# A change to a kernel

A Trainium2 kernel in Tile for eight cores. Each change is traced through the code before it is run; then its result is given, and at the end why.

## The reference

~~~python
import numpy as np
import jax
import jax.numpy as jnp
def _softmax(x, axis=-1):
    return jax.nn.softmax(x, axis=axis)
def _gelu(x):
    return jax.nn.gelu(x, approximate=True)
def _silu(x):
    return jax.nn.silu(x)
def _sigmoid(x):
    return jax.nn.sigmoid(x)
def _layernorm(x, axis=-1, eps=1e-05):
    m = jnp.mean(x, axis=axis, keepdims=True)
    v = jnp.var(x, axis=axis, keepdims=True)
    return (x - m) / jnp.sqrt(v + eps)
def _scatter_add(tgt, idx, src, axis=0):
    return tgt.at[idx].add(src)
def _segment_sum(src, seg, n):
    return jax.ops.segment_sum(src, seg, n)
kernel_name = 'mk_seq_preln_d1_jaxref_r4_5ad24f'
def setup_float32(seed: int=0):
    np.random.seed(seed)
    _w = jnp.asarray
    def _L0_attn_setup():
        import jax, jax.numpy as jnp
        import numpy as np
        EMB = 256
        HEADS = 16
        key = jax.random.key(0)
        ks = jax.random.split(key, 6)
        s = 1.0 / np.sqrt(EMB)
        x = jax.random.normal(ks[0], (2, 512, EMB), dtype=jnp.float32)
        Wk = jax.random.normal(ks[1], (EMB, EMB), dtype=jnp.float32) * s
        Wq = jax.random.normal(ks[2], (EMB, EMB), dtype=jnp.float32) * s
        Wv = jax.random.normal(ks[3], (EMB, EMB), dtype=jnp.float32) * s
        Wo = jax.random.normal(ks[4], (EMB, EMB), dtype=jnp.float32) * s
        bo = jax.random.normal(ks[5], (EMB,), dtype=jnp.float32) * s
        return {'x': x, 'Wk': Wk, 'Wq': Wq, 'Wv': Wv, 'Wo': Wo, 'bo': bo}
    _L0_attn_in = _L0_attn_setup()
    def _L0_ffn_setup():
        import jax, jax.numpy as jnp
        import numpy as np
        B, T, D = (4, 512, 256)
        H, DH, E, SEL = (8, 64, 5, 2)
        def _topk_mask(logits, k):
            _, idx = jax.lax.top_k(logits, k)
            return jnp.sum(jax.nn.one_hot(idx, logits.shape[-1], dtype=logits.dtype), axis=-2)
        key = jax.random.key(0)
        ks = jax.random.split(key, 7)
        s = 0.02
        x = jax.random.normal(ks[0], (B, T, D), dtype=jnp.float32)
        Wq = jax.random.normal(ks[1], (D, H * DH), dtype=jnp.float32) * s
        Wk = jax.random.normal(ks[2], (D, H * DH), dtype=jnp.float32) * s
        Ws = jax.random.normal(ks[3], (D, H * E), dtype=jnp.float32) * s
        Wd = jax.random.normal(ks[4], (D, H * E), dtype=jnp.float32) * s
        Wv = jax.random.normal(ks[5], (E, D, DH), dtype=jnp.float32) * s
        Wo = jax.random.normal(ks[6], (E, DH, D), dtype=jnp.float32) * s
        return {'x': x, 'Wq': Wq, 'Wk': Wk, 'Ws': Ws, 'Wd': Wd, 'Wv': Wv, 'Wo': Wo}
    _L0_ffn_in = _L0_ffn_setup()
    _d = {'L0_attn_x': _L0_attn_in['x'], 'L0_attn_Wk': _L0_attn_in['Wk'], 'L0_attn_Wq': _L0_attn_in['Wq'], 'L0_attn_Wv': _L0_attn_in['Wv'], 'L0_attn_Wo': _L0_attn_in['Wo'], 'L0_attn_bo': _L0_attn_in['bo'], 'L0_ffn_Wq': _L0_ffn_in['Wq'], 'L0_ffn_Wk': _L0_ffn_in['Wk'], 'L0_ffn_Ws': _L0_ffn_in['Ws'], 'L0_ffn_Wd': _L0_ffn_in['Wd'], 'L0_ffn_Wv': _L0_ffn_in['Wv'], 'L0_ffn_Wo': _L0_ffn_in['Wo']}
    _x0 = _d['L0_attn_x']
    _d['L0_attn_x'] = jax.random.normal(jax.random.fold_in(jax.random.key(0), 1), (32, 512, 256), dtype=_x0.dtype)
    del _x0
    return _d
def reference_float32(L0_attn_x, L0_attn_Wk, L0_attn_Wq, L0_attn_Wv, L0_attn_Wo, L0_attn_bo, L0_ffn_Wq, L0_ffn_Wk, L0_ffn_Ws, L0_ffn_Wd, L0_ffn_Wv, L0_ffn_Wo):
    def _L0_attn_ref(x, Wk, Wq, Wv, Wo, bo):
        import jax, jax.numpy as jnp
        import numpy as np
        EMB = 256
        HEADS = 16
        b, seq, emb = x.shape
        h = HEADS
        hd = emb // h
        k = (x @ Wk.T).reshape(b, seq, h, hd).transpose(0, 2, 1, 3)
        q = (x @ Wq.T).reshape(b, seq, h, hd).transpose(0, 2, 1, 3)
        v = (x @ Wv.T).reshape(b, seq, h, hd).transpose(0, 2, 1, 3)
        scores = jnp.einsum('bhqd,bhkd->bhqk', q, k) / jnp.sqrt(jnp.float32(emb))
        attn = jax.nn.softmax(scores, axis=-1)
        out = jnp.einsum('bhqk,bhkd->bhqd', attn, v)
        out = out.transpose(0, 2, 1, 3).reshape(b, seq, emb)
        return out @ Wo.T + bo
    def _L0_ffn_ref(x, Wq, Wk, Ws, Wd, Wv, Wo):
        import jax, jax.numpy as jnp
        import numpy as np
        B, T, D = (4, 512, 256)
        H, DH, E, SEL = (8, 64, 5, 2)
        def _topk_mask(logits, k):
            _, idx = jax.lax.top_k(logits, k)
            return jnp.sum(jax.nn.one_hot(idx, logits.shape[-1], dtype=logits.dtype), axis=-2)
        e, d, dh = Wv.shape
        h = Wq.shape[1] // dh
        b, t, _ = x.shape
        scale = dh ** (-0.5)
        q = (x @ Wq).reshape(b, t, h, dh).transpose(0, 2, 1, 3)
        k = (x @ Wk).reshape(b, t, h, dh).transpose(0, 2, 1, 3)
        gl_v = (x @ Ws).reshape(b, t, h, e)
        wv = _topk_mask(gl_v, SEL) * jax.nn.sigmoid(gl_v)
        xv = jnp.einsum('btd,edk->btek', x, Wv)
        v = jnp.einsum('bthe,btek->bhtk', wv, xv)
        scores = jnp.einsum('bhid,bhjd->bhij', q * scale, k)
        probs = jax.nn.softmax(scores, axis=-1)
        attn = jnp.einsum('bhij,bhjd->bihd', probs, v)
        gl_o = (x @ Wd).reshape(b, t, h, e)
        mask_o = _topk_mask(gl_o, SEL)
        out = jnp.einsum('bthe,bthk,ekd->btd', mask_o, attn, Wo)
        return out
    x = L0_attn_x
    x = x + _L0_attn_ref(_layernorm(x, axis=-1), L0_attn_Wk, L0_attn_Wq, L0_attn_Wv, L0_attn_Wo, L0_attn_bo)
    x = x + _L0_ffn_ref(_layernorm(x, axis=-1), L0_ffn_Wq, L0_ffn_Wk, L0_ffn_Ws, L0_ffn_Wd, L0_ffn_Wv, L0_ffn_Wo)
    return x
_drawn_inputs = setup_float32
def setup_float32(seed=0):
    import zlib
    import numpy as np
    out = dict(_drawn_inputs(seed))
    spreads = {}
    factors = {'L0_attn_Wk': 2.908,
     'L0_attn_Wq': 2.859,
     'L0_ffn_Wq': 8.0,
     'L0_ffn_Wk': 8.0,
     'L0_ffn_Ws': 6.204,
     'L0_ffn_Wd': 5.668,
     'L0_ffn_Wv': 2.857,
     'L0_ffn_Wo': 2.765}
    for name, (base, spread) in spreads.items():
        noise = np.random.default_rng([zlib.crc32(name.encode()), seed]).standard_normal(out[name].shape)
        drawn = base * np.exp(spread * noise) if base else spread * noise
        out[name] = jnp.asarray(drawn.astype(out[name].dtype))
    for name, factor in factors.items():
        out[name] = (out[name] * factor).astype(out[name].dtype)
    return out
def setup_inputs():
    return {k: jnp.asarray(v).astype(jnp.bfloat16) for k, v in setup_float32(0).items()}
def reference(**inputs):
    out = reference_float32(**{k: v.astype(jnp.float32) for k, v in inputs.items()})
    return jax.tree.map(lambda v: v.astype(jnp.bfloat16), out)
~~~

## The kernel

This version passes the check below.

~~~python
import concourse.tile as tile
import concourse.bass as bass
from concourse import mybir
from concourse.masks import make_identity
dt = mybir.dt
A = mybir.AluOpType
F = mybir.ActivationFunctionType
AX = mybir.AxisListType
BF = dt.bfloat16
FP = dt.float32
HF = dt.float16
NB = 4
def input_shard_spec():
    return {"L0_attn_x": (("core_a", "core_b", "hbm"), None, None)}
def kernel(tc, ins, outs):
    nc = tc.nc
    x = ins["L0_attn_x"]
    out = outs[0]
    eps_ln = 1e-5
    from contextlib import ExitStack
    with ExitStack() as es:
        cst = es.enter_context(tc.sbuf_pool(name="cst", bufs=1))
        b2 = es.enter_context(tc.sbuf_pool(name="b2", bufs=2))
        b3 = es.enter_context(tc.sbuf_pool(name="b3", bufs=3))
        pp = es.enter_context(tc.sbuf_pool(name="pp", bufs=6))
        psS = es.enter_context(tc.psum_pool(name="psS", bufs=3))
        psM = es.enter_context(tc.psum_pool(name="psM", bufs=2))
        xt = [cst.tile([128, 4, 256], BF, name=f"x{b}") for b in range(NB)]
        for b in range(1):
            nc.sync.dma_start(out=xt[b][:], in_=x[b].rearrange("(p t) d -> p t d", t=4))
        ident = cst.tile([128, 128], BF, name="ident")
        make_identity(nc, ident[:])
        identh = cst.tile([128, 128], HF, name="identh")
        nc.vector.tensor_copy(identh[:], ident[:])
        wnat = {}
        for i, n in enumerate(["Wk", "Wq", "Wv", "Wo"]):
            wnat[n] = cst.tile([128, 2, 256], BF, name=f"nat{n}")
            eng = nc.scalar if i % 2 == 0 else nc.sync
            eng.dma_start(out=wnat[n][:], in_=ins["L0_attn_" + n][:].rearrange("(c p) i -> p c i", p=128))
        for b in range(1, NB):
            nc.sync.dma_start(out=xt[b][:], in_=x[b].rearrange("(p t) d -> p t d", t=4))
        bo = cst.tile([128, 256], BF, name="bo")
        nc.gpsimd.memset(bo[:], 0.0)
        nc.sync.dma_start(out=bo[0:1, :], in_=ins["L0_attn_bo"][:].unsqueeze(0))
        ones0 = cst.tile([128, 128], BF, name="ones0")
        nc.gpsimd.memset(ones0[:], 0.0)
        nc.gpsimd.memset(ones0[0:1, :], 1.0)
        wq2 = cst.tile([128, 2, 512], BF, name="wq2")
        nc.sync.dma_start(out=wq2[:], in_=ins["L0_ffn_Wq"][:].rearrange("(c p) n -> p c n", p=128))
        wk2 = cst.tile([128, 2, 512], BF, name="wk2")
        nc.sync.dma_start(out=wk2[:], in_=ins["L0_ffn_Wk"][:].rearrange("(c p) n -> p c n", p=128))
        wvg = cst.tile([128, 2, 400], BF, name="wvg")
        for c in range(2):
            nc.sync.dma_start(out=wvg[:, c, 0:320].rearrange("p (e k) -> p e k", e=5),
                              in_=ins["L0_ffn_Wv"][:, 128 * c:128 * c + 128, :].rearrange("e p k -> p e k"))
        nc.sync.dma_start(out=wvg[:, :, 320:360], in_=ins["L0_ffn_Ws"][:].rearrange("(c p) n -> p c n", p=128))
        nc.sync.dma_start(out=wvg[:, :, 360:400], in_=ins["L0_ffn_Wd"][:].rearrange("(c p) n -> p c n", p=128))
        wo2 = cst.tile([128, 3, 256], BF, name="wo2")
        nc.gpsimd.memset(wo2[:, 2, :], 0.0)
        wo2f = ins["L0_ffn_Wo"][:].rearrange("e k d -> (e k) d")
        nc.sync.dma_start(out=wo2[:, 0:2, :], in_=wo2f[0:256, :].rearrange("(c p) d -> p c d", p=128))
        nc.sync.dma_start(out=wo2[0:64, 2, :], in_=wo2f[256:320, :])
        mhalf = cst.tile([128, 4], FP, name="mhalf")
        nc.gpsimd.memset(mhalf[:], -0.5)
        V1 = [cst.tile([128, 4, 16, 18], HF, name=f"V1_{i}") for i in range(2)]
        V2 = [cst.tile([128, 4, 8, 66], HF, name=f"V2_{i}") for i in range(2)]
        U = [cst.tile([128, 4, 384], HF, name=f"U_{i}") for i in range(2)]
        for i in range(2):
            nc.gpsimd.memset(V1[i][:], 1.0)
            nc.gpsimd.memset(V2[i][:], 1.0)
            nc.gpsimd.memset(U[i][:], 0.0)
        R1 = cst.tile([128, NB, 64], FP, name="R1")
        R2 = cst.tile([128, NB, 32], FP, name="R2")
        wT = {}
        for n in ["Wk", "Wq", "Wv", "Wo"]:
            tp = psM.tile([128, 2, 256], BF, name="m")
            for c in range(2):
                for k in range(2):
                    nc.tensor.transpose(tp[:, k, 128 * c:128 * c + 128], wnat[n][:, c, 128 * k:128 * k + 128], ident[:])
            if n == "Wk":
                for par in range(2):
                    t = cst.tile([128, 2, 256], BF, name=f"wTk{par}")
                    nc.vector.memset(t[:], 0.0)
                    v = lambda a: a.rearrange("p c (s two d) -> p (c s) two d", two=2, d=16)[:, :, par, :]
                    nc.vector.tensor_copy(v(t[:]), v(tp[:]))
                    wT[f"Wk{par}"] = t
            else:
                t = cst.tile([128, 2, 256], BF, name=f"wT{n}")
                nc.vector.tensor_copy(t[:], tp[:])
                wT[n] = t
        st = [dict() for _ in range(NB)]
        def layernorm_T(src, b, which):
            bs = b3.tile([128, 4, 6], FP, name="bs")
            mv = b3.tile([128, 4, 2], FP, name="mv")
            for t in range(4):
                nc.vector.bn_stats(bs[:, t, :], src[:, t, :])
                nc.vector.bn_aggr(mv[:, t, :], bs[:, t, :])
            ve = b3.tile([128, 4], FP, name="ve")
            nc.vector.tensor_scalar(ve[:], mv[:, :, 1], eps_ln, None, A.add)
            rs = b3.tile([128, 4], FP, name="rs")
            nc.gpsimd.tensor_tensor(rs[:], ve[:], mhalf[:], A.pow)
            nm = b3.tile([128, 4], FP, name="nm")
            nc.vector.scalar_tensor_tensor(nm[:], mv[:, :, 0], -1.0, rs[:], A.mult, A.mult)
            xn = b2.tile([128, 4, 256], HF, name="xn")
            for t in range(4):
                nc.gpsimd.tensor_scalar(xn[:, t, :], src[:, t, :], rs[:, t:t + 1], nm[:, t:t + 1], A.mult, A.add)
            tp = psM.tile([128, 2, 512], HF, name="m")
            for k in range(2):
                for t in range(4):
                    nc.tensor.transpose(tp[:, k, 128 * t:128 * t + 128], xn[:, t, 128 * k:128 * k + 128], identh[:])
            xT = b2.tile([128, 2, 512], HF, name=f"xT{which}")
            nc.vector.tensor_copy(xT[:], tp[:])
            return xT
        def prep1(b):
            xT = layernorm_T(xt[b], b, 1)
            qT = b2.tile([128, 2, 512], HF, name="q1T")
            kT = b2.tile([128, 2, 2, 512], HF, name="k1T")
            for c in range(2):
                for par in range(2):
                    ps = psM.tile([128, 512], FP, name="m")
                    for k in range(2):
                        nc.tensor.matmul(ps[:], wT[f"Wk{par}"][:, k, 128 * c:128 * c + 128], xT[:, k, :], start=(k == 0), stop=(k == 1))
                    nc.vector.tensor_copy(kT[:, c, par, :], ps[:])
                ps = psM.tile([128, 512], FP, name="m")
                for k in range(2):
                    nc.tensor.matmul(ps[:], wT["Wq"][:, k, 128 * c:128 * c + 128], xT[:, k, :], start=(k == 0), stop=(k == 1))
                nc.vector.tensor_copy(qT[:, c, :], ps[:])
            for tpair in range(2):
                ps = psM.tile([128, 2, 256], FP, name="m")
                for j in range(2):
                    t = 2 * tpair + j
                    for k in range(2):
                        nc.tensor.matmul(ps[:, j, :], xT[:, k, 128 * t:128 * t + 128], wT["Wv"][:, k, :], start=(k == 0), stop=(k == 1))
                nc.vector.tensor_copy(V1[b % 2][:, 2 * tpair:2 * tpair + 2, :, 0:16], ps[:].rearrange("p t (h d) -> p t h d", d=16))
            st[b].update(q1=qT, k1=kT)
        def attn1(b):
            qT, kT = st[b]["q1"], st[b]["k1"]
            O1 = b2.tile([128, 4, 256], HF, name="O1")
            for c in range(2):
                for par in range(2):
                    acc = None
                    for qt in range(4):
                        S = [psS.tile([128, 2, 4, 128], FP, name="S") for _ in range(2)]
                        for kt in range(4):
                            for s in range(4):
                                nc.tensor.matmul(S[s // 2][:, s % 2, kt, :], kT[32 * s:32 * s + 32, c, par, 128 * kt:128 * kt + 128],
                                                 qT[32 * s:32 * s + 32, c, 128 * qt:128 * qt + 128], start=True, stop=True)
                        P = []
                        for i in range(2):
                            p = pp.tile([128, 2, 4, 128], BF, name="P")
                            nc.scalar.activation(p[:], S[i][:], F.Exp, scale=1.0 / 16.0)
                            P.append(p)
                        if qt % 2 == 0:
                            acc = psM.tile([128, 2, 4, 17], FP, name="m")
                        for s in range(4):
                            h = 8 * c + 2 * s + par
                            for kt in range(4):
                                nc.tensor.matmul(acc[:, qt % 2, s, :], P[s // 2][:, s % 2, kt, :], V1[b % 2][:, kt, h, 0:17],
                                                 start=(kt == 0), stop=(kt == 3))
                        if qt % 2 == 1:
                            o = ((c * 2 + par) * 2 + qt // 2) * 8
                            r = R1[:, b, o:o + 8].rearrange("p (t s) -> p t s", t=2)
                            nc.vector.reciprocal(r, acc[:, :, :, 16])
                            dst = O1[:, qt - 1:qt + 1, 128 * c:128 * c + 128].rearrange("p t (s two d) -> p t s two d", two=2, d=16)[:, :, :, par, :]
                            nc.vector.tensor_tensor(dst, acc[:, :, :, 0:16], r.unsqueeze(3).broadcast_to([128, 2, 4, 16]), A.mult)
            st[b]["O1"] = O1
        def mid(b):
            O1 = st[b]["O1"]
            tp = psM.tile([128, 2, 512], HF, name="m")
            for k in range(2):
                for t in range(4):
                    nc.tensor.transpose(tp[:, k, 128 * t:128 * t + 128], O1[:, t, 128 * k:128 * k + 128], identh[:])
            oT = b2.tile([128, 2, 512], HF, name="oT")
            nc.vector.tensor_copy(oT[:], tp[:])
            x2 = b3.tile([128, 4, 256], FP, name="x2")
            for tpair in range(2):
                ps = psM.tile([128, 2, 256], FP, name="m")
                for j in range(2):
                    t = 2 * tpair + j
                    for k in range(2):
                        nc.tensor.matmul(ps[:, j, :], oT[:, k, 128 * t:128 * t + 128], wT["Wo"][:, k, :], start=(k == 0), stop=False)
                    nc.tensor.matmul(ps[:, j, :], ones0[:], bo[:], start=False, stop=True)
                nc.vector.tensor_tensor(x2[:, 2 * tpair:2 * tpair + 2, :], ps[:], xt[b][:, 2 * tpair:2 * tpair + 2, :], A.add)
            st[b]["x2"] = x2
            xT = layernorm_T(x2, b, 2)
            xv = b2.tile([128, 4, 320], HF, name="xv")
            gl = b2.tile([128, 4, 16, 5], FP, name="gl")
            for t in range(4):
                ps = psM.tile([128, 400], FP, name="m")
                for k in range(2):
                    nc.tensor.matmul(ps[:], xT[:, k, 128 * t:128 * t + 128], wvg[:, k, :], start=(k == 0), stop=(k == 1))
                nc.vector.tensor_scalar(xv[:, t, :], ps[:, 0:320], 0.5, None, A.mult)
                nc.vector.tensor_copy(gl[:, t, :, :], ps[:, 320:400].rearrange("p (g e) -> p g e", e=5))
            glf = gl[:].rearrange("p t g e -> p (t g) e")
            th = b2.tile([128, 4, 40], FP, name="th")
            nc.scalar.activation(th[:], gl[:, :, 0:8, :], F.Tanh, scale=0.5)
            m1 = b2.tile([128, 64], FP, name="m1")
            nc.vector.tensor_reduce(m1[:], glf, AX.X, A.max)
            eq = b2.tile([128, 64, 5], FP, name="eq")
            m1b = m1[:].unsqueeze(2).broadcast_to([128, 64, 5])
            nc.vector.tensor_tensor(eq[:], glf, m1b, A.is_equal)
            nc.vector.scalar_tensor_tensor(eq[:], eq[:], -1e30, glf, A.mult, A.add)
            nc.vector.tensor_reduce(m1[:], eq[:], AX.X, A.max)
            msk = b2.tile([128, 4, 80], HF, name="msk")
            nc.vector.tensor_tensor(msk[:].rearrange("p t (g e) -> p (t g) e", e=5), glf, m1b, A.is_ge)
            wv = b2.tile([128, 4, 40, 2], HF, name="wv")
            mo = b2.tile([128, 4, 40, 2], HF, name="mo")
            for t in range(4):
                nc.vector.scalar_tensor_tensor(wv[:, t, :, :], th[:, t, :].unsqueeze(2).broadcast_to([128, 40, 2]), 1.0,
                                               msk[:, t, 0:40].unsqueeze(2).broadcast_to([128, 40, 2]), A.add, A.mult)
            nc.vector.tensor_copy(mo[:], msk[:, :, 40:80].unsqueeze(3).broadcast_to([128, 4, 40, 2]))
            st[b]["mo"] = mo
            q2 = b2.tile([128, 4, 512], HF, name="q2")
            k2 = b2.tile([128, 4, 512], HF, name="k2")
            for p in range(4):
                for w, d in ((wq2, q2), (wk2, k2)):
                    ps = psM.tile([128, 512], FP, name="m")
                    for k in range(2):
                        nc.tensor.matmul(ps[:], w[:, k, 128 * p:128 * p + 128], xT[:, k, :], start=(k == 0), stop=(k == 1))
                    nc.vector.tensor_copy(d[:, p, :], ps[:])
            st[b].update(q2=q2, k2=k2)
            for t in range(4):
                pr = b2.tile([128, 8, 5, 64], HF, name="pr")
                moe_prod(pr, xv[:, t, :].rearrange("p (e k) -> p e k", e=5).unsqueeze(1).broadcast_to([128, 8, 5, 64]), wv[:, t, :, :])
                s1 = b2.tile([128, 8, 2, 64], HF, name="s1")
                nc.gpsimd.tensor_tensor(s1[:], pr[:, :, 0:2, :], pr[:, :, 2:4, :], A.add)
                s2 = b2.tile([128, 8, 64], HF, name="s2")
                nc.gpsimd.tensor_tensor(s2[:], s1[:, :, 0, :], s1[:, :, 1, :], A.add)
                nc.gpsimd.tensor_tensor(V2[b % 2][:, t, :, 0:64], s2[:], pr[:, :, 4, :], A.add)
        def moe_prod(pr, a, w):
            nc.vector.tensor_tensor(pr[:].rearrange("p h e (a b) -> p h e a b", b=2),
                                    a.rearrange("p h e (a b) -> p h e a b", b=2),
                                    w.rearrange("p (h e) b -> p h e b", e=5).unsqueeze(3).broadcast_to([128, 8, 5, 32, 2]), A.mult)
        def attn2(b):
            q2, k2 = st[b]["q2"], st[b]["k2"]
            O2 = b2.tile([128, 4, 8, 64], HF, name="O2")
            st[b]["O2"] = O2
            for qh in range(2):
                for p in range(4):
                    S = [psS.tile([128, 4, 256], FP, name="S") for _ in range(2)]
                    for kt in range(4):
                        for h in range(2):
                            nc.tensor.matmul(S[h][:, kt, :], k2[64 * h:64 * h + 64, p, 128 * kt:128 * kt + 128],
                                             q2[64 * h:64 * h + 64, p, 256 * qh:256 * qh + 256], start=True, stop=True)
                    P = []
                    for h in range(2):
                        pt = pp.tile([128, 4, 256], BF, name="P")
                        nc.scalar.activation(pt[:], S[h][:], F.Exp, scale=0.125)
                        P.append(pt)
                    acc = psM.tile([128, 2, 2, 65], FP, name="m")
                    for h in range(2):
                        for j in range(2):
                            for kt in range(4):
                                nc.tensor.matmul(acc[:, j, h, :], P[h][:, kt, 128 * j:128 * j + 128], V2[b % 2][:, kt, 2 * p + h, 0:65],
                                                 start=(kt == 0), stop=(kt == 3))
                    o = (qh * 4 + p) * 4
                    r = R2[:, b, o:o + 4].rearrange("p (t s) -> p t s", t=2)
                    nc.vector.reciprocal(r, acc[:, :, :, 64])
                    nc.vector.tensor_tensor(O2[:, 2 * qh:2 * qh + 2, 2 * p:2 * p + 2, :], acc[:, :, :, 0:64],
                                            r.unsqueeze(3).broadcast_to([128, 2, 2, 64]), A.mult)
        def fin(b, cc):
            O2, mo, x2 = st[b]["O2"], st[b]["mo"], st[b]["x2"]
            Ub = U[b % 2]
            y = b2.tile([128, 4, 256], BF, name="y")
            for tpair in range(2):
                uT = b2.tile([128, 2, 3, 128], HF, name="uT")
                tp = psM.tile([128, 2, 3, 128], HF, name="m")
                for j in range(2):
                    t = 2 * tpair + j
                    pr = b2.tile([128, 8, 5, 64], HF, name="pr")
                    moe_prod(pr, O2[:, t, :, :].unsqueeze(2).broadcast_to([128, 8, 5, 64]), mo[:, t, :, :])
                    prf = pr[:].rearrange("p h e k -> p h (e k)")
                    s1 = b2.tile([128, 4, 320], HF, name="o1s")
                    nc.gpsimd.tensor_tensor(s1[:], prf[:, 0:4, :], prf[:, 4:8, :], A.add)
                    s2 = b2.tile([128, 2, 320], HF, name="o2s")
                    nc.gpsimd.tensor_tensor(s2[:], s1[:, 0:2, :], s1[:, 2:4, :], A.add)
                    nc.gpsimd.tensor_tensor(Ub[:, t, 0:320], s2[:, 0, :], s2[:, 1, :], A.add)
                    for k in range(3):
                        nc.tensor.transpose(tp[:, j, k, :], Ub[:, t, 128 * k:128 * k + 128], identh[:])
                nc.vector.tensor_copy(uT[:], tp[:])
                ps = psM.tile([128, 2, 256], FP, name="m")
                for j in range(2):
                    for k in range(3):
                        nc.tensor.matmul(ps[:, j, :], uT[:, j, k, :], wo2[:, k, :], start=(k == 0), stop=(k == 2))
                nc.vector.tensor_tensor(y[:, 2 * tpair:2 * tpair + 2, :], ps[:], x2[:, 2 * tpair:2 * tpair + 2, :], A.add)
            cc.remote_dma_broadcast_einops(every[b][:], y[:].rearrange("p t d -> p (t d)"), remote_sem=cc.sems[b], repeat="R p f -> S R p f")
            cc.wait_inc(cc.sems[b], 16, acquire=[every[b][:]])
            nc.sync.dma_start(out=out[:].rearrange("(r b) (p t) d -> b r p (t d)", b=NB, t=4)[b], in_=every[b][:])
        every = [nc.dram_tensor(f"ev{b}", [8, 128, 1024], BF) for b in range(NB)]
        with tc.collective(replica_groups=[list(range(8))], shared_outs=[e[:] for e in every], sems=NB) as cc:
            prep1(0)
            attn1(0)
            prep1(1)
            mid(0)
            attn1(1)
            prep1(2)
            mid(1)
            attn2(0)
            attn1(2)
            fin(0, cc)
            prep1(3)
            attn2(1)
            mid(2)
            attn1(3)
            fin(1, cc)
            attn2(2)
            mid(3)
            fin(2, cc)
            attn2(3)
            fin(3, cc)
~~~

## The check

Each version is built for the chip and then run in the instruction-level simulator with its race detector on. The run must end, and the outputs must be finite and agree with the reference within bounds. A version can fail by a data race, a semaphore race, a deadlock, NaN or inf, wrong values, a read of memory that it has not written, or a refusal by the build. The simulator fills memory that was never written with NaN and refuses most reads of bytes that still belong to an earlier tile. Tile gives a tile its slot at its first write; tiles of one tag take their slots in the order in which the code first writes them, while other ready work may be reordered; a deadlock over slots is found when the kernel is built.

## Change 1, to the kernel above

~~~diff
--- before.py
+++ after.py
@@ -22,7 +22,7 @@
         cst = es.enter_context(tc.sbuf_pool(name="cst", bufs=1))
         b2 = es.enter_context(tc.sbuf_pool(name="b2", bufs=2))
         b3 = es.enter_context(tc.sbuf_pool(name="b3", bufs=3))
-        pp = es.enter_context(tc.sbuf_pool(name="pp", bufs=6))
+        pp = es.enter_context(tc.sbuf_pool(name="pp", bufs=8))
         psS = es.enter_context(tc.psum_pool(name="psS", bufs=3))
         psM = es.enter_context(tc.psum_pool(name="psM", bufs=2))
         xt = [cst.tile([128, 4, 256], BF, name=f"x{b}") for b in range(NB)]
@@ -63,12 +63,15 @@
         mhalf = cst.tile([128, 4], FP, name="mhalf")
         nc.gpsimd.memset(mhalf[:], -0.5)
         V1 = [cst.tile([128, 4, 16, 18], HF, name=f"V1_{i}") for i in range(2)]
-        V2 = [cst.tile([128, 4, 8, 66], HF, name=f"V2_{i}") for i in range(2)]
-        U = [cst.tile([128, 4, 384], HF, name=f"U_{i}") for i in range(2)]
+        V2 = [cst.tile([128, 4, 8, 66], HF, name=f"V2_{i}") for i in range(3)]
+        PR = [cst.tile([128, 2624], HF, name=f"PR{i}") for i in range(2)]
+        SS = [cst.tile([128, 1344], HF, name=f"SS{i}") for i in range(2)]
         for i in range(2):
             nc.gpsimd.memset(V1[i][:], 1.0)
+            nc.gpsimd.memset(PR[i][:, 2560:2624], 0.0)
+            nc.gpsimd.memset(SS[i][:, 1280:1344], 0.0)
+        for i in range(3):
             nc.gpsimd.memset(V2[i][:], 1.0)
-            nc.gpsimd.memset(U[i][:], 0.0)
         R1 = cst.tile([128, NB, 64], FP, name="R1")
         R2 = cst.tile([128, NB, 32], FP, name="R2")
         wT = {}
@@ -77,19 +80,14 @@
             for c in range(2):
                 for k in range(2):
                     nc.tensor.transpose(tp[:, k, 128 * c:128 * c + 128], wnat[n][:, c, 128 * k:128 * k + 128], ident[:])
-            if n == "Wk":
-                for par in range(2):
-                    t = cst.tile([128, 2, 256], BF, name=f"wTk{par}")
-                    nc.vector.memset(t[:], 0.0)
-                    v = lambda a: a.rearrange("p c (s two d) -> p (c s) two d", two=2, d=16)[:, :, par, :]
-                    nc.vector.tensor_copy(v(t[:]), v(tp[:]))
-                    wT[f"Wk{par}"] = t
-            else:
-                t = cst.tile([128, 2, 256], BF, name=f"wT{n}")
-                nc.vector.tensor_copy(t[:], tp[:])
-                wT[n] = t
+            t = cst.tile([128, 2, 256], BF, name=f"wT{n}")
+            nc.vector.tensor_copy(t[:], tp[:])
+            wT[n] = t
+        pmask = cst.tile([128, 2], FP, name="pmask")
+        for par in range(2):
+            nc.vector.tensor_reduce(pmask[:, par:par + 1], ident[:].rearrange("p (s two d) -> p s two d", two=2, d=16)[:, :, par, :], AX.XY, A.add)
         st = [dict() for _ in range(NB)]
-        def layernorm_T(src, b, which):
+        def ln_apply(src):
             bs = b3.tile([128, 4, 6], FP, name="bs")
             mv = b3.tile([128, 4, 2], FP, name="mv")
             for t in range(4):
@@ -104,27 +102,36 @@
             xn = b2.tile([128, 4, 256], HF, name="xn")
             for t in range(4):
                 nc.gpsimd.tensor_scalar(xn[:, t, :], src[:, t, :], rs[:, t:t + 1], nm[:, t:t + 1], A.mult, A.add)
+            return xn
+        def transpose_all(src, name):
             tp = psM.tile([128, 2, 512], HF, name="m")
             for k in range(2):
                 for t in range(4):
-                    nc.tensor.transpose(tp[:, k, 128 * t:128 * t + 128], xn[:, t, 128 * k:128 * k + 128], identh[:])
-            xT = b2.tile([128, 2, 512], HF, name=f"xT{which}")
-            nc.vector.tensor_copy(xT[:], tp[:])
-            return xT
+                    nc.tensor.transpose(tp[:, k, 128 * t:128 * t + 128], src[:, t, 128 * k:128 * k + 128], identh[:])
+            d = b2.tile([128, 2, 512], HF, name=name)
+            nc.vector.tensor_copy(d[:], tp[:])
+            return d
         def prep1(b):
-            xT = layernorm_T(xt[b], b, 1)
+            xn = ln_apply(xt[b])
+            yield 0, 4
+            xT = transpose_all(xn, "xT1")
+            yield 0.6, 1
             qT = b2.tile([128, 2, 512], HF, name="q1T")
             kT = b2.tile([128, 2, 2, 512], HF, name="k1T")
             for c in range(2):
+                ps = psM.tile([128, 512], FP, name="m")
+                for k in range(2):
+                    nc.tensor.matmul(ps[:], wT["Wk"][:, k, 128 * c:128 * c + 128], xT[:, k, :], start=(k == 0), stop=(k == 1))
+                kd = b2.tile([128, 512], HF, name="kd")
+                nc.vector.tensor_copy(kd[:], ps[:])
                 for par in range(2):
-                    ps = psM.tile([128, 512], FP, name="m")
-                    for k in range(2):
-                        nc.tensor.matmul(ps[:], wT[f"Wk{par}"][:, k, 128 * c:128 * c + 128], xT[:, k, :], start=(k == 0), stop=(k == 1))
-                    nc.vector.tensor_copy(kT[:, c, par, :], ps[:])
+                    nc.vector.tensor_scalar(kT[:, c, par, :], kd[:], pmask[:, par:par + 1], None, A.mult)
+                yield 0.55, 0
                 ps = psM.tile([128, 512], FP, name="m")
                 for k in range(2):
                     nc.tensor.matmul(ps[:], wT["Wq"][:, k, 128 * c:128 * c + 128], xT[:, k, :], start=(k == 0), stop=(k == 1))
                 nc.vector.tensor_copy(qT[:, c, :], ps[:])
+                yield 0.55, 0
             for tpair in range(2):
                 ps = psM.tile([128, 2, 256], FP, name="m")
                 for j in range(2):
@@ -132,46 +139,11 @@
                     for k in range(2):
                         nc.tensor.matmul(ps[:, j, :], xT[:, k, 128 * t:128 * t + 128], wT["Wv"][:, k, :], start=(k == 0), stop=(k == 1))
                 nc.vector.tensor_copy(V1[b % 2][:, 2 * tpair:2 * tpair + 2, :, 0:16], ps[:].rearrange("p t (h d) -> p t h d", d=16))
+                yield 0.55, 0
             st[b].update(q1=qT, k1=kT)
-        def attn1(b):
-            qT, kT = st[b]["q1"], st[b]["k1"]
-            O1 = b2.tile([128, 4, 256], HF, name="O1")
-            for c in range(2):
-                for par in range(2):
-                    acc = None
-                    for qt in range(4):
-                        S = [psS.tile([128, 2, 4, 128], FP, name="S") for _ in range(2)]
-                        for kt in range(4):
-                            for s in range(4):
-                                nc.tensor.matmul(S[s // 2][:, s % 2, kt, :], kT[32 * s:32 * s + 32, c, par, 128 * kt:128 * kt + 128],
-                                                 qT[32 * s:32 * s + 32, c, 128 * qt:128 * qt + 128], start=True, stop=True)
-                        P = []
-                        for i in range(2):
-                            p = pp.tile([128, 2, 4, 128], BF, name="P")
-                            nc.scalar.activation(p[:], S[i][:], F.Exp, scale=1.0 / 16.0)
-                            P.append(p)
-                        if qt % 2 == 0:
-                            acc = psM.tile([128, 2, 4, 17], FP, name="m")
-                        for s in range(4):
-                            h = 8 * c + 2 * s + par
-                            for kt in range(4):
-                                nc.tensor.matmul(acc[:, qt % 2, s, :], P[s // 2][:, s % 2, kt, :], V1[b % 2][:, kt, h, 0:17],
-                                                 start=(kt == 0), stop=(kt == 3))
-                        if qt % 2 == 1:
-                            o = ((c * 2 + par) * 2 + qt // 2) * 8
-                            r = R1[:, b, o:o + 8].rearrange("p (t s) -> p t s", t=2)
-                            nc.vector.reciprocal(r, acc[:, :, :, 16])
-                            dst = O1[:, qt - 1:qt + 1, 128 * c:128 * c + 128].rearrange("p t (s two d) -> p t s two d", two=2, d=16)[:, :, :, par, :]
-                            nc.vector.tensor_tensor(dst, acc[:, :, :, 0:16], r.unsqueeze(3).broadcast_to([128, 2, 4, 16]), A.mult)
-            st[b]["O1"] = O1
         def mid(b):
-            O1 = st[b]["O1"]
-            tp = psM.tile([128, 2, 512], HF, name="m")
-            for k in range(2):
-                for t in range(4):
-                    nc.tensor.transpose(tp[:, k, 128 * t:128 * t + 128], O1[:, t, 128 * k:128 * k + 128], identh[:])
-            oT = b2.tile([128, 2, 512], HF, name="oT")
-            nc.vector.tensor_copy(oT[:], tp[:])
+            oT = transpose_all(st[b]["O1"], "oT")
+            yield 0.6, 1
             x2 = b3.tile([128, 4, 256], FP, name="x2")
             for tpair in range(2):
                 ps = psM.tile([128, 2, 256], FP, name="m")
@@ -181,8 +153,12 @@
                         nc.tensor.matmul(ps[:, j, :], oT[:, k, 128 * t:128 * t + 128], wT["Wo"][:, k, :], start=(k == 0), stop=False)
                     nc.tensor.matmul(ps[:, j, :], ones0[:], bo[:], start=False, stop=True)
                 nc.vector.tensor_tensor(x2[:, 2 * tpair:2 * tpair + 2, :], ps[:], xt[b][:, 2 * tpair:2 * tpair + 2, :], A.add)
+                yield 0.8, 0
             st[b]["x2"] = x2
-            xT = layernorm_T(x2, b, 2)
+            xn = ln_apply(x2)
+            yield 0, 5
+            xT = transpose_all(xn, "xT2")
+            yield 0.6, 1
             xv = b2.tile([128, 4, 320], HF, name="xv")
             gl = b2.tile([128, 4, 16, 5], FP, name="gl")
             for t in range(4):
@@ -191,6 +167,7 @@
                     nc.tensor.matmul(ps[:], xT[:, k, 128 * t:128 * t + 128], wvg[:, k, :], start=(k == 0), stop=(k == 1))
                 nc.vector.tensor_scalar(xv[:, t, :], ps[:, 0:320], 0.5, None, A.mult)
                 nc.vector.tensor_copy(gl[:, t, :, :], ps[:, 320:400].rearrange("p (g e) -> p g e", e=5))
+                yield 0.45, 0
             glf = gl[:].rearrange("p t g e -> p (t g) e")
             th = b2.tile([128, 4, 40], FP, name="th")
             nc.scalar.activation(th[:], gl[:, :, 0:8, :], F.Tanh, scale=0.5)
@@ -208,103 +185,200 @@
             for t in range(4):
                 nc.vector.scalar_tensor_tensor(wv[:, t, :, :], th[:, t, :].unsqueeze(2).broadcast_to([128, 40, 2]), 1.0,
                                                msk[:, t, 0:40].unsqueeze(2).broadcast_to([128, 40, 2]), A.add, A.mult)
-            nc.vector.tensor_copy(mo[:], msk[:, :, 40:80].unsqueeze(3).broadcast_to([128, 4, 40, 2]))
             st[b]["mo"] = mo
             q2 = b2.tile([128, 4, 512], HF, name="q2")
             k2 = b2.tile([128, 4, 512], HF, name="k2")
+            st[b].update(q2=q2, k2=k2)
+            def vtile(t):
+                pr = b2.tile([128, 8, 5, 64], HF, name="pr")
+                for hh in range(2):
+                    moe_prod(pr[:, 4 * hh:4 * hh + 4], xv[:, t, :].rearrange("p (e k) -> p e k", e=5).unsqueeze(1).broadcast_to([128, 4, 5, 64]),
+                             wv[:, t, 20 * hh:20 * hh + 20, :], 4)
+                s1 = b2.tile([128, 8, 2, 64], HF, name="s1")
+                nc.gpsimd.tensor_tensor(s1[:], pr[:, :, 0:2, :], pr[:, :, 2:4, :], A.add)
+                s2 = b2.tile([128, 8, 64], HF, name="s2")
+                nc.gpsimd.tensor_tensor(s2[:], s1[:, :, 0, :], s1[:, :, 1, :], A.add)
+                nc.gpsimd.tensor_tensor(V2[b % 3][:, t, :, 0:64], s2[:], pr[:, :, 4, :], A.add)
             for p in range(4):
+                vtile(p)
                 for w, d in ((wq2, q2), (wk2, k2)):
                     ps = psM.tile([128, 512], FP, name="m")
                     for k in range(2):
                         nc.tensor.matmul(ps[:], w[:, k, 128 * p:128 * p + 128], xT[:, k, :], start=(k == 0), stop=(k == 1))
                     nc.vector.tensor_copy(d[:, p, :], ps[:])
-            st[b].update(q2=q2, k2=k2)
-            for t in range(4):
-                pr = b2.tile([128, 8, 5, 64], HF, name="pr")
-                moe_prod(pr, xv[:, t, :].rearrange("p (e k) -> p e k", e=5).unsqueeze(1).broadcast_to([128, 8, 5, 64]), wv[:, t, :, :])
-                s1 = b2.tile([128, 8, 2, 64], HF, name="s1")
-                nc.gpsimd.tensor_tensor(s1[:], pr[:, :, 0:2, :], pr[:, :, 2:4, :], A.add)
-                s2 = b2.tile([128, 8, 64], HF, name="s2")
-                nc.gpsimd.tensor_tensor(s2[:], s1[:, :, 0, :], s1[:, :, 1, :], A.add)
-                nc.gpsimd.tensor_tensor(V2[b % 2][:, t, :, 0:64], s2[:], pr[:, :, 4, :], A.add)
-        def moe_prod(pr, a, w):
-            nc.vector.tensor_tensor(pr[:].rearrange("p h e (a b) -> p h e a b", b=2),
+                    yield 0.55, 0
+            nc.vector.tensor_copy(mo[:], msk[:, :, 40:80].unsqueeze(3).broadcast_to([128, 4, 40, 2]))
+        def moe_prod(pr, a, w, h):
+            nc.vector.tensor_tensor(pr.rearrange("p h e (a b) -> p h e a b", b=2),
                                     a.rearrange("p h e (a b) -> p h e a b", b=2),
-                                    w.rearrange("p (h e) b -> p h e b", e=5).unsqueeze(3).broadcast_to([128, 8, 5, 32, 2]), A.mult)
-        def attn2(b):
-            q2, k2 = st[b]["q2"], st[b]["k2"]
-            O2 = b2.tile([128, 4, 8, 64], HF, name="O2")
-            st[b]["O2"] = O2
-            for qh in range(2):
-                for p in range(4):
-                    S = [psS.tile([128, 4, 256], FP, name="S") for _ in range(2)]
+                                    w.rearrange("p (h e) b -> p h e b", e=5).unsqueeze(3).broadcast_to([128, h, 5, 32, 2]), A.mult)
+        def fin(b, cc, tiles, pool_add):
+            O2, mo, x2, y = st[b]["O2"], st[b]["mo"], st[b]["x2"], st[b]["y"]
+            for t in tiles:
+                pr = PR[t % 2]
+                for hh in range(2):
+                    moe_prod(pr[:, 1280 * hh:1280 * hh + 1280].rearrange("p (h e k) -> p h e k", h=4, e=5),
+                             O2[:, t, 4 * hh:4 * hh + 4, :].unsqueeze(2).broadcast_to([128, 4, 5, 64]), mo[:, t, 20 * hh:20 * hh + 20, :], 4)
+                if pool_add:
+                    src, nh = SS[t % 2], 4
+                    nc.gpsimd.tensor_tensor(src[:, 0:1280], pr[:, 0:1280], pr[:, 1280:2560], A.add)
+                    yield 0, 3
+                else:
+                    src, nh = pr, 8
+                    yield 0, 1
+                tp = psM.tile([128, 3, 128], FP, name="m")
+                for k in range(3):
+                    for h in range(nh):
+                        nc.tensor.matmul(tp[:, k, :], src[:, 320 * h + 128 * k:320 * h + 128 * k + 128], identh[:], start=(h == 0), stop=(h == nh - 1))
+                uT = b2.tile([128, 3, 128], HF, name="uT")
+                nc.vector.tensor_copy(uT[:], tp[:])
+                yield 0.07 * 3 * nh, 1
+                ps = psM.tile([128, 256], FP, name="m")
+                for k in range(3):
+                    nc.tensor.matmul(ps[:], uT[:, k, :], wo2[:, k, :], start=(k == 0), stop=(k == 2))
+                nc.vector.tensor_tensor(y[:, t, :], ps[:], x2[:, t, :], A.add)
+                yield 0.4, 0
+                if t == 3:
+                    cc.remote_dma_broadcast_einops(every[b][:], y[:].rearrange("p t d -> p (t d)"), remote_sem=cc.sems[b], repeat="R p f -> S R p f")
+                    yield 0, 4
+                    cc.wait_inc(cc.sems[b], 16, acquire=[every[b][:]])
+                    nc.sync.dma_start(out=out[:].rearrange("(r b) (p t) d -> b r p (t d)", b=NB, t=4)[b], in_=every[b][:])
+        class A1:
+            def __init__(self, b, c, par, qt):
+                self.b, self.c, self.par, self.qt = b, c, par, qt
+            def S(self):
+                b, c, par, qt = self.b, self.c, self.par, self.qt
+                if "O1" not in st[b]:
+                    st[b]["O1"] = b2.tile([128, 4, 256], HF, name="O1")
+                qT, kT = st[b]["q1"], st[b]["k1"]
+                S = [psS.tile([128, 2, 4, 128], FP, name="S") for _ in range(2)]
+                for kt in range(4):
+                    for s in range(4):
+                        nc.tensor.matmul(S[s // 2][:, s % 2, kt, :], kT[32 * s:32 * s + 32, c, par, 128 * kt:128 * kt + 128],
+                                         qT[32 * s:32 * s + 32, c, 128 * qt:128 * qt + 128], start=True, stop=True)
+                self.P = []
+                for i in range(2):
+                    p = pp.tile([128, 2, 4, 128], BF, name="P")
+                    nc.scalar.activation(p[:], S[i][:], F.Exp, scale=1.0 / 16.0)
+                    self.P.append(p)
+            def pv(self, acc):
+                b = self.b
+                for s in range(4):
+                    h = 8 * self.c + 2 * s + self.par
                     for kt in range(4):
-                        for h in range(2):
-                            nc.tensor.matmul(S[h][:, kt, :], k2[64 * h:64 * h + 64, p, 128 * kt:128 * kt + 128],
-                                             q2[64 * h:64 * h + 64, p, 256 * qh:256 * qh + 256], start=True, stop=True)
-                    P = []
+                        nc.tensor.matmul(acc[:, self.qt % 2, s, :], self.P[s // 2][:, s % 2, kt, :], V1[b % 2][:, kt, h, 0:17],
+                                         start=(kt == 0), stop=(kt == 3))
+            def PV(self, prev):
+                if self.qt % 2 == 0:
+                    return 0
+                b, c, par, qt = self.b, self.c, self.par, self.qt
+                acc = psM.tile([128, 2, 4, 17], FP, name="m")
+                prev.pv(acc)
+                self.pv(acc)
+                o = ((c * 2 + par) * 2 + qt // 2) * 8
+                r = R1[:, b, o:o + 8].rearrange("p (t s) -> p t s", t=2)
+                nc.vector.reciprocal(r, acc[:, :, :, 16])
+                dst = st[b]["O1"][:, qt - 1:qt + 1, 128 * c:128 * c + 128].rearrange("p t (s two d) -> p t s two d", two=2, d=16)[:, :, :, par, :]
+                nc.vector.tensor_tensor(dst, acc[:, :, :, 0:16], r.unsqueeze(3).broadcast_to([128, 2, 4, 16]), A.mult)
+                return 1.0
+        class A2:
+            def __init__(self, b, qh, p):
+                self.b, self.qh, self.p = b, qh, p
+            def S(self):
+                b, qh, p = self.b, self.qh, self.p
+                if "O2" not in st[b]:
+                    st[b]["O2"] = b2.tile([128, 4, 8, 64], HF, name="O2")
+                    st[b]["y"] = b2.tile([128, 4, 256], BF, name="y")
+                q2, k2 = st[b]["q2"], st[b]["k2"]
+                S = [psS.tile([128, 4, 256], FP, name="S") for _ in range(2)]
+                for kt in range(4):
                     for h in range(2):
-                        pt = pp.tile([128, 4, 256], BF, name="P")
-                        nc.scalar.activation(pt[:], S[h][:], F.Exp, scale=0.125)
-                        P.append(pt)
-                    acc = psM.tile([128, 2, 2, 65], FP, name="m")
-                    for h in range(2):
-                        for j in range(2):
-                            for kt in range(4):
-                                nc.tensor.matmul(acc[:, j, h, :], P[h][:, kt, 128 * j:128 * j + 128], V2[b % 2][:, kt, 2 * p + h, 0:65],
-                                                 start=(kt == 0), stop=(kt == 3))
-                    o = (qh * 4 + p) * 4
-                    r = R2[:, b, o:o + 4].rearrange("p (t s) -> p t s", t=2)
-                    nc.vector.reciprocal(r, acc[:, :, :, 64])
-                    nc.vector.tensor_tensor(O2[:, 2 * qh:2 * qh + 2, 2 * p:2 * p + 2, :], acc[:, :, :, 0:64],
-                                            r.unsqueeze(3).broadcast_to([128, 2, 2, 64]), A.mult)
-        def fin(b, cc):
-            O2, mo, x2 = st[b]["O2"], st[b]["mo"], st[b]["x2"]
-            Ub = U[b % 2]
-            y = b2.tile([128, 4, 256], BF, name="y")
-            for tpair in range(2):
-                uT = b2.tile([128, 2, 3, 128], HF, name="uT")
-                tp = psM.tile([128, 2, 3, 128], HF, name="m")
-                for j in range(2):
-                    t = 2 * tpair + j
-                    pr = b2.tile([128, 8, 5, 64], HF, name="pr")
-                    moe_prod(pr, O2[:, t, :, :].unsqueeze(2).broadcast_to([128, 8, 5, 64]), mo[:, t, :, :])
-                    prf = pr[:].rearrange("p h e k -> p h (e k)")
-                    s1 = b2.tile([128, 4, 320], HF, name="o1s")
-                    nc.gpsimd.tensor_tensor(s1[:], prf[:, 0:4, :], prf[:, 4:8, :], A.add)
-                    s2 = b2.tile([128, 2, 320], HF, name="o2s")
-                    nc.gpsimd.tensor_tensor(s2[:], s1[:, 0:2, :], s1[:, 2:4, :], A.add)
-                    nc.gpsimd.tensor_tensor(Ub[:, t, 0:320], s2[:, 0, :], s2[:, 1, :], A.add)
-                    for k in range(3):
-                        nc.tensor.transpose(tp[:, j, k, :], Ub[:, t, 128 * k:128 * k + 128], identh[:])
-                nc.vector.tensor_copy(uT[:], tp[:])
-                ps = psM.tile([128, 2, 256], FP, name="m")
-                for j in range(2):
-                    for k in range(3):
-                        nc.tensor.matmul(ps[:, j, :], uT[:, j, k, :], wo2[:, k, :], start=(k == 0), stop=(k == 2))
-                nc.vector.tensor_tensor(y[:, 2 * tpair:2 * tpair + 2, :], ps[:], x2[:, 2 * tpair:2 * tpair + 2, :], A.add)
-            cc.remote_dma_broadcast_einops(every[b][:], y[:].rearrange("p t d -> p (t d)"), remote_sem=cc.sems[b], repeat="R p f -> S R p f")
-            cc.wait_inc(cc.sems[b], 16, acquire=[every[b][:]])
-            nc.sync.dma_start(out=out[:].rearrange("(r b) (p t) d -> b r p (t d)", b=NB, t=4)[b], in_=every[b][:])
+                        nc.tensor.matmul(S[h][:, kt, :], k2[64 * h:64 * h + 64, p, 128 * kt:128 * kt + 128],
+                                         q2[64 * h:64 * h + 64, p, 256 * qh:256 * qh + 256], start=True, stop=True)
+                self.P = []
+                for h in range(2):
+                    pt = pp.tile([128, 4, 256], BF, name="P")
+                    nc.scalar.activation(pt[:], S[h][:], F.Exp, scale=0.125)
+                    self.P.append(pt)
+            def PV(self, prev):
+                b, qh, p, P = self.b, self.qh, self.p, self.P
+                acc = psM.tile([128, 2, 2, 65], FP, name="m")
+                for h in range(2):
+                    for j in range(2):
+                        for kt in range(4):
+                            nc.tensor.matmul(acc[:, j, h, :], P[h][:, kt, 128 * j:128 * j + 128], V2[b % 3][:, kt, 2 * p + h, 0:65],
+                                             start=(kt == 0), stop=(kt == 3))
+                o = (qh * 4 + p) * 4
+                r = R2[:, b, o:o + 4].rearrange("p (t s) -> p t s", t=2)
+                nc.vector.reciprocal(r, acc[:, :, :, 64])
+                nc.vector.tensor_tensor(st[b]["O2"][:, 2 * qh:2 * qh + 2, 2 * p:2 * p + 2, :], acc[:, :, :, 0:64],
+                                        r.unsqueeze(3).broadcast_to([128, 2, 2, 64]), A.mult)
+                return 0.6
+        a1 = lambda b: [("a1", b, A1(b, c, par, qt)) for c in range(2) for par in range(2) for qt in range(4)]
+        a2 = lambda b: [("a2", b, A2(b, qh, p)) for qh in range(2) for p in range(4)]
+        phases = a1(0) + a1(1) + a2(0) + a1(2) + a1(3) + a2(1) + a2(2) + a2(3)
+        LAG = 2
         every = [nc.dram_tensor(f"ev{b}", [8, 128, 1024], BF) for b in range(NB)]
         with tc.collective(replica_groups=[list(range(8))], shared_outs=[e[:] for e in every], sems=NB) as cc:
-            prep1(0)
-            attn1(0)
-            prep1(1)
-            mid(0)
-            attn1(1)
-            prep1(2)
-            mid(1)
-            attn2(0)
-            attn1(2)
-            fin(0, cc)
-            prep1(3)
-            attn2(1)
-            mid(2)
-            attn1(3)
-            fin(1, cc)
-            attn2(2)
-            mid(3)
-            fin(2, cc)
-            attn2(3)
-            fin(3, cc)
+            threads = []
+            done = set()
+            now = 0
+            def start(key, gen, delay):
+                threads.append([key, gen, now + delay])
+            def step(th):
+                try:
+                    cost, delay = next(th[1])
+                    th[2] = now + delay
+                    return cost
+                except StopIteration:
+                    threads.remove(th)
+                    done.add(th[0])
+                    finished(th[0])
+                    return 0
+            fins = []
+            def finished(key):
+                if key == ("p", 0):
+                    start(("p", 1), prep1(1), 0)
+                if key[0] == "f":
+                    fins.pop(0)
+                    if fins:
+                        start(*fins[0])
+            def aux(budget):
+                while budget > 0:
+                    for th in threads:
+                        if th[2] <= now:
+                            budget -= step(th)
+                            break
+                    else:
+                        return
+            def drain(key):
+                while key not in done:
+                    step([t for t in threads if t[0] == key][0])
+            with tc.manual_schedule(engines={mybir.EngineType.PE, mybir.EngineType.Activation}):
+                start(("p", 0), prep1(0), 0)
+                drain(("p", 0))
+                n = len(phases)
+                for i in range(n + LAG):
+                    now = i
+                    budget = 1.3
+                    if i < n:
+                        kind, b, ph = phases[i]
+                        drain(("p" if kind == "a1" else "m", b))
+                        ph.S()
+                    j = i - LAG
+                    if j >= 0:
+                        kind, b, ph = phases[j]
+                        budget -= ph.PV(phases[j - 1][2] if j else None)
+                        last = j == n - 1 or phases[j + 1][:2] != (kind, b)
+                        if last and kind == "a1":
+                            start(("m", b), mid(b), 1)
+                            if b < 2:
+                                start(("p", b + 2), prep1(b + 2), 8)
+                        if kind == "a2" and ph.p == 3:
+                            tl = [0, 1] if ph.qh == 0 else [2, 3]
+                            fins.append((("f", b, ph.qh), fin(b, cc, tl, b < 3 or ph.qh == 0), 1))
+                            if len(fins) == 1:
+                                start(*fins[0])
+                    aux(budget)
+                while threads:
+                    step(threads[0])
~~~

### Trace

1. The diff, hunk by hunk.
- `pp` goes from 6 to 8 slots of tag "P", 2048 bytes each.
- `V2` gets a third copy (index `b % 3`). `U` goes; static `PR` [128, 2624] and `SS` [128, 1344] arrive with zeroed tails.
- `wTk0`/`wTk1` become one `wTWk`, plus `pmask` [128, 2].
- `layernorm_T` splits into `ln_apply` and `transpose_all`; `prep1` and `mid` become generators; `kd` is new.
- `mid` puts `vtile` between projections and writes `mo` last.
- `fin` sums heads through matmuls on `identh` and runs in two halves.
- Attention becomes `A1`/`A2` phases with `LAG = 2`, and PE and Activation follow `tc.manual_schedule`.

2. `pmask`: is the parity right? Row p of `ident` holds its 1 at column p; the view keeps columns with (p // 16) % 2 == par, so the XY sum is 1 or 0. `kT[:, c, par, :]` is `kd` times that [P, 1] scalar, and partition p of chunk c belongs to head 8c + 2s + par. This equals zeroed weight columns. The VectorE page of the Trainium skill allows a [P, 1] scalar read at its own dtype. Closed.

3. `fin` slices: for k = 2, `src[:, 320 * h + 256 : 320 * h + 384]` runs 64 columns into the next head. The last head ends at 2240 + 384 = 2624 in `PR` and 960 + 384 = 1344 in `SS`, exactly the widths. The tails are zeroed by `memset(PR[i][:, 2560:2624], 0.0)` and `memset(SS[i][:, 1280:1344], 0.0)`. Extra columns become rows 64–127 of chunk 2, which meet `wo2[64:128, 2, :]` = 0. All values are finite and no byte is unwritten. The `SS` add pairs head h with h + 4, so four matmuls complete the sum.

4. PSUM: "S" is 4096 bytes, two banks, times 3 = 6 banks; "m" is at most 2048 bytes, times 2 = 2. The new `tp` is 1536 bytes in fp32. Its three groups run one after another, so a later start clears only bits of finished groups, which the PSUM page says leaves data alone. In `A1.S` each row group s writes its own 2 KiB half of an S tile, so row tiles do not share a bank.

5. "P" slots: iteration i issues exp(i), then PV(i-2). An odd a1 PV also reads the previous phase. At i = 5, P of phases 2, 3, 4, 5 are live: 8 tiles, 8 slots. Exp(i) reuses phase i-4; if i-4 is even its last reader is PV(i-3), issued at iteration i-1; if odd, PV(i-4). At the a1-to-a2 turn, i = 73, PV(71) reads 70 and 71: again 8. Closed.

6. Fixed PE order can deadlock if an early copy needs a slot freed by a later PE instruction. Indices: a1(0) 0–15, a1(1) 16–31, a2(0) 32–39, a1(2) 40–55, a1(3) 56–71, a2(1) 72–79, a2(2) 80–87, a2(3) 88–95. Budgets are 1.3 and 0.3 alternately in a1, 0.7 in a2.

7. Does `mid(3)` write q2 and k2 before a2(1) has read the old ones? It starts at i = 73, ready at 74: transposes at 74, x2 at 75 and 76, layernorm at 77 with delay 5, transposes at 82, the four `wvg` steps at 83–84, first q2 at 85. The last S of a2(1) is issued at 79. Closed by `yield 0, 5` and the 0.7 budgets.

8. `x2` has 3 slots, and x2(3) at 75 takes x2(0)'s. fin(0,0) begins at 40, is held behind mid(1) and prep1(3), and ends at 56. fin(0,1) runs t = 2 at 57–61 and t = 3 at 62–66; its last read of x2(0) is issued at 66, before 75. Closed.

9. Prep side: prep1(2) starts after PV(15) and writes `V1[0]`, q1T and k1T after a1(0) has read them; prep1(3) starts after PV(31). O1(2) reuses O1(0), transposed at 18; O1(3) reuses O1(1), transposed at 34. At most two `xn` are live: mid(1) at 40 and prep1(3) at 41, after prep1(2)'s transposes at 36. `V2[0]` is rewritten by mid(3) long after a2(0).

10. Does O2(3) wait on something later? PV(88) at i = 90 first writes O2(3), into O2(1)'s slot. fin(1) is late: t = 0 starts at 78 and finishes at 82, then mid(3) eats the budget, t = 1's product comes at 88, and fin(1,1) starts only at 93. So O2(3)'s DVE write, holding an "m" slot, waits for products of t = 2 and 3 written later in the code. This is an inversion.

11. Follow it for a cycle. The t = 2 product writes `PR[0]`, last read by t = 0's Pool add, whose `SS[0]` was freed by fin(0) matmuls. The t = 3 product writes `PR[1]`, last read by t = 1's Pool add into `SS[1]`, last read by fin(0,1) t = 3 on PE at 65. O2(1) and mo(1) are complete. Neither product needs a PE instruction after PV(88), nor a fresh pool slot. `manual_schedule` names only PE and Activation, so DVE and Pool work that is ready can go first. The products run, O2(1) is released, and PV(88)'s result leaves "m". No cycle; a builder that froze DVE order too would find one.

12. `mo(3)`, written last in `mid(3)`, waits for the same products, is read only by fin(3), and holds no "m" slot. q2(2) and mo(2) follow a2(0) and fin(0). `y(2)` and `y(3)` follow the chained `fins`, so broadcasts precede reuse.

13. fin(3,1) uses `src, nh = pr, 8`: PE reads `PR` directly and both halves were written by `moe_prod`. Each `cc.sems[b]` has one broadcast and one wait for 16, as before; only t = 3 sends, after all four y rows. Bookkeeping holds: `finished` starts the next fin, and the last loop drains everything.

14. Space: growth is about 10 KiB per partition on a total near 175 KiB, against about 208 usable. Pool operands are all SBUF; DVE operands take at most one PSUM input.

15. Weighing: no wrong index or unwritten byte was found. The riskiest access is O2(3)'s first write ahead of fin(1,1)'s reads; it closes because `PR` is read by Pool (`nc.gpsimd.tensor_tensor(src[:, 0:1280], ...)`), not by a later matmul. The forecast is a pass, with slot deadlock as the main residual risk.

Verdict before the run: it passes the check (chance of passing: 74 in 100).

### Result

The version passed the check.

## Why change 1 passed

A near version gave wrong values:

~~~text
AssertionError: relative error 6.045048e-01 > 2e-2
assert 0.6045048356398126 < 0.02
~~~

From that version to this one (the hunks that bear on the fault; 3 others are left out):

~~~diff
--- before.py
+++ after.py
@@ -335,13 +336,12 @@
                     finished(th[0])
                     return 0
+            fins = []
             def finished(key):
                 if key == ("p", 0):
                     start(("p", 1), prep1(1), 0)
-                elif key[0] == "p" and key[1] in (1, 2):
-                    b = key[1] + 1
-                    if b == 2:
-                        start(("p", 2), prep1(2), 0)
-                elif key == ("m", 0):
-                    start(("p", 3), prep1(3), 8)
+                if key[0] == "f":
+                    fins.pop(0)
+                    if fins:
+                        start(*fins[0])
             def aux(budget):
                 while budget > 0:
@@ -373,7 +373,11 @@
                         if last and kind == "a1":
                             start(("m", b), mid(b), 1)
+                            if b < 2:
+                                start(("p", b + 2), prep1(b + 2), 8)
                         if kind == "a2" and ph.p == 3:
                             tl = [0, 1] if ph.qh == 0 else [2, 3]
-                            start(("f", b, ph.qh), fin(b, cc, tl, b < 3 or ph.qh == 0), 1)
+                            fins.append((("f", b, ph.qh), fin(b, cc, tl, b < 3 or ph.qh == 0), 1))
+                            if len(fins) == 1:
+                                start(*fins[0])
                     aux(budget)
                 while threads:
~~~

The easiest break is a static buffer rewritten in program order before its old reader is written. Tile then orders the reader after the new data, with no race or wait to report. It bears on `V1`, `PR` and `SS` because each is one fixed tile, with no fresh slot to wait for.

Here `start(("p", b + 2), prep1(b + 2), 8)` follows the last a1 PV of batch b, so `V1[0]` is refilled only after PV(15) at i = 17. The `fins` list lets one `fin` run at a time, so `SS[t % 2]` is read by its matmuls before another `fin` refills it.

The near version lacked both. It started `prep1(2)` when `prep1(1)` ended, at i = 8 by hand count. Its `V1[0]` copies fall at i = 15 and 16, before the V matmuls of phases 14 and 15, both issued at i = 17 (PV of an even phase only returns 0), so those two phases of batch 0 used batch 2's values. Its `fin` threads also overlapped: at i = 88 `fin(1,1)` filled `SS[0]` for t = 2, then `fin(2,0)` refilled it for t = 0 before those matmuls.

Either gives finite wrong values, as in "relative error 6.045048e-01". The message names neither, and each alone is not run. If that version kept the first kernel's `V2[b % 2]` (the hunk is not printed), that was safe by count: PV(79) is at 81, `mid(3)`'s first `vtile` at 85.

On a chip. No chip run of this version is shown, and a pass in the simulator leaves that open.

The trace in hindsight. The forecast was right. Step 9 decided much of it: it placed `prep1(2)` after PV(15), the order the near version lacked. Step 8 recounts correctly: `fin(0,0)` at 40 to 56, the two tiles of `fin(0,1)` at 57 to 66. Step 10's counts also hold: t = 1's product at 88, `fin(1,1)` at 93.

The trace never asked whether two `fin` generators could share `PR` and `SS` across a yield; step 12 uses the chained `fins` only for `y`. Step 11 rests on a guess that DVE and Pool stay free under `manual_schedule`, whose rules are not printed; the pass shows no cycle arose here.

To carry over. When generators interleave work on static tiles, find for each rewrite the trip at which it is written and check that every reader of the old contents is written earlier, including readers that sit after a `yield` in another generator.
